# A change to a kernel

A Trainium2 kernel in raw Bass. Each change is traced through the code before it is run; then its result is given, and at the end why.

## The inputs

From the reference program:

~~~python
kernel_name = 'mk_prb_d2_jaxref_r8_58c9eb'
~~~

The reference program's inputs, by name, type and shape:

~~~text
L0_attn_hidden_states: float32 [2, 1024, 128]
L0_attn_q_w: float32 [768, 128]
L0_attn_k_w: float32 [768, 128]
L0_attn_v_w: float32 [192, 128]
L0_attn_a_w: float32 [6, 128]
L0_attn_b_w: float32 [6, 128]
L0_attn_g_w: float32 [192, 128]
L0_attn_o_w: float32 [128, 192]
L0_attn_conv_q_w: float32 [768, 4]
L0_attn_conv_k_w: float32 [768, 4]
L0_attn_conv_v_w: float32 [192, 4]
L0_attn_A_log: float32 [6]
L0_attn_dt_bias: float32 [6]
L0_attn_norm_weight: float32 [192]
L0_ffn_Wqkv: float32 [6, 128, 3072]
L0_ffn_q_scale: float32 [6, 64]
L0_ffn_k_scale: float32 [6, 64]
L0_ffn_Wo: float32 [6, 1024, 128]
L0_ffn_ln_g: float32 [6, 128]
L0_ffn_ln_b: float32 [6, 128]
L0_ffn_W1: float32 [6, 128, 682]
L0_ffn_b1: float32 [6, 682]
L0_ffn_W2: float32 [6, 341, 128]
L0_ffn_b2: float32 [6, 128]
L1_attn_Wq: float32 [128, 128]
L1_attn_bq: float32 [128]
L1_attn_Wk: float32 [128, 128]
L1_attn_bk: float32 [128]
L1_attn_Wv: float32 [128, 128]
L1_attn_bv: float32 [128]
L1_attn_Wo: float32 [128, 128]
L1_attn_bo: float32 [128]
L1_ffn_col_emb: float32 [16, 128]
L1_ffn_gate_w1: float32 [128, 64]
L1_ffn_gate_b1: float32 [64]
L1_ffn_gate_w2: float32 [64, 16]
L1_ffn_gate_b2: float32 [16]
L1_ffn_W_cols: float32 [16, 128, 32]
L1_ffn_b_cols: float32 [16, 32]
L1_ffn_proj_w: float32 [512, 128]
L1_ffn_proj_b: float32 [128]
L1_ffn_ln_g: float32 [128]
L1_ffn_ln_b: float32 [128]
~~~

## The kernel

This version passes the check below. Parts that the changes do not touch are left out, as marked.

~~~python
from contextlib import ExitStack
from dataclasses import dataclass
import numpy as np
import concourse.bass as bass
from concourse import mybir
F32 = mybir.dt.float32
BF16 = mybir.dt.bfloat16
I32 = mybir.dt.int32
ALU = mybir.AluOpType
ACT = mybir.ActivationFunctionType
AX = mybir.AxisListType.X
P = 128
BATCH, SEQ, D = 2, 1024, 128
NT = BATCH * SEQ // P
TB = SEQ // P
NEG = -1e30
EXP_MAX = 87.0
def buffers(nc, ctx):
    taken = []
    def sb(name, shape, dt=F32):
        return ctx.enter_context(nc.sbuf_tensor(name, shape, dt))
    def ps(name, shape, dt=F32):
        return ctx.enter_context(nc.psum_tensor(name, shape, dt))
    def sem(name):
        taken.append(nc.alloc_semaphore(name))
        return taken[-1]
# ... lines 27 to 45 left out
        last = eng.tensor_tensor(y, tmp, y, ALU.mult)
# ... lines 47 to 49 left out
def normalise(nc, x, xn, xnT, ident, tag, begin_loads):
    GT = 4
    with ExitStack() as ctx:
        sb, ps, sem = buffers(nc, ctx)
# ... lines 54 to 91 left out
def gated_delta(nc, x, xn, ident, identb, dram, load_inputs):
    with ExitStack() as ctx:
        sb, ps, sem = buffers(nc, ctx)
# ... lines 95 to 98 left out
        logdecay = sb("logdecay", [P, NT, GH])
        decay = sb("decay", [P, 3, NT, GH])
        rinv = sb("rinv", [P, 2 * GH, NT])
        cleared = sem("cleared")
        with ExitStack() as first:
# ... lines 104 to 110 left out
            tri = wsb("d_tri", [P, 3, P])
# ... lines 112 to 117 left out
            with nc.Block() as block:
# ... lines 119 to 122 left out
                def _(pool):
                    pool.memset(xnT[:, :, 0:KCONV - 1], 0.0)
                    pool.memset(vT[:], 0.0).then_inc(cleared, 1)
                    pool.wait_ge(cleared, 1)
# ... lines 127 to 132 left out
GH, HK, HV, KCONV = 6, 128, 32, 4
# ... lines 134 to 136 left out
LEVELS = 7
FIRST, LAST = 4, LEVELS - 1
BLK = 1 << FIRST
# ... lines 140 to 143 left out
AMT = 4
def delta_inputs(nc, ident, xnT, qT, kT, vT, gate, beta, rinv, decay, weights):
    beta, logdecay = beta
    with ExitStack() as ctx:
        sb, ps, sem = buffers(nc, ctx)
        w_qkv, w_abg, w_conv, dt_bias, a_log, tri, w_ld = weights
# ... lines 150 to 164 left out
        sums = norms[1]
        init = sem("d_init")
# ... lines 167 to 185 left out
        def rows(f):
# ... lines 187 to 195 left out
        def _(pe):
            pe.wait_ge(w_ld, 96)
            pe.wait_ge(init, 1)
            with pe.Fori(0, BATCH) as b:
                for f in range(NBLK):
# ... lines 201 to 209 left out
                    if f >= 2:
# ... lines 211 to 215 left out
                        for c in range(SEQ // 512):
                            mm = pe.matmul(norms[c][0:2 * GH, :], unit[:, 2 * GH - 1 - head:4 * GH - 1 - head],
                                           sqd[f % 2][:, 512 * c:512 * c + 512], start=(head == 0), stop=(head == 2 * GH - 1),
                                           skip_group_check=True)
# ... lines 220 to 238 left out
        def _(act):
            act.wait_ge(init, 1)
            act.wait_ge(w_ld, 96)
            with act.Fori(0, BATCH) as b:
# ... lines 243 to 265 left out
                for c in range(2):
                    last = act.activation(ssqT[:, bass.ds(b, 1), 512 * c:512 * c + 512].rearrange("p a t -> p (a t)"),
                                          norms[c][0:2 * GH, :], ACT.Copy)
                last.then_inc(norm_rdy, 1)
            for t in range(NT):
                act.wait_ge(z_done, t + 1)
                act.activation(gate[:, t, :], zp[t % 2][:, 2 * GH:2 * GH + VD], ACT.Silu)
                act.activation(zab[:, t, :], zp[t % 2][:, 0:2 * GH], ACT.Copy).then_inc(z_rdy, 1)
            act.wait_ge(z_rdy, NT)
            act.wait_ge(gate_step, 1)
            act.activation(beta[:], beta[:], ACT.Exp, scale=-1.0).then_inc(act_step, 1)
            act.activation(a_log[:], a_log[:], ACT.Exp).then_inc(act_step, 1)
            act.wait_ge(gate_step, 3)
            act.activation(e1[:], s1[:], ACT.Exp, scale=-1.0).then_inc(act_step, 1)
            act.wait_ge(sums_done, 1)
            act.activation(decay[:].rearrange("p a t h -> p (a t h)"), sums[:, 0:3 * SMALL], ACT.Exp).then_inc(act_step, 1)
            act.wait_ge(act_step, 4)
        @block.vector
        def _(dve):
            dve.memset(unit[:], 0.0).then_inc(unit_rdy, 1)
            dve.wait_ge(unit_rdy, 1)
            dve.memset(unit[:, 2 * GH - 1:2 * GH], 1.0).then_inc(init, 1)
# ... lines 288 to 292 left out
            with dve.Fori(0, BATCH) as b:
                for f in range(NBLK):
                    i = b * NBLK + f
                    m = rows(f)
# ... lines 297 to 314 left out
            def over(row):
                return row[:].rearrange("p (o h) -> p o h", o=1).to_broadcast([P, NT, GH])
            dve.wait_ge(z_rdy, NT)
            step(dve.tensor_scalar(beta[:], zab[:, :, GH:2 * GH], -EXP_MAX, None, ALU.max))
            step(dve.tensor_tensor(za[:], zab[:, :, 0:GH], over(dt_bias), ALU.add))
# ... lines 320 to 330 left out
            step(dve.scalar_tensor_tensor(pl[:], pl[:], 2.0, za[:], ALU.mult, ALU.add))
            step(dve.scalar_tensor_tensor(logdecay[:], pl[:], -1.0, over(a_log), ALU.mult, ALU.mult))
            assert steps == GATE_G - 1
            step(dve.tensor_scalar(logdecay[:], logdecay[:], NEG, None, ALU.max))
            step(dve.tensor_scalar(beta[:], beta[:], 1.0, None, ALU.add))
            step(dve.reciprocal(beta[:], beta[:]))
        @block.gpsimd
        def _(pool):
            pool.wait_ge(ssq_rdy, 1)
            flat = rinv[:].rearrange("p f t -> p (f t)")
            rsqrt(pool, flat, ssq[:], rs_tmp[:], 0.0, 1e-6, rinv_step, 0, tick["pool"])
            pool.wait_ge(rinv_step, RSQRT_STEPS)
            pool.tensor_scalar(rinv[:, 0:GH, :], rinv[:, 0:GH, :], float(HK) ** -0.5, None, ALU.mult).then_inc(rinv_rdy, 1)
            pool.wait_ge(rinv_rdy, 1)
def delta_chunks(nc, spare, ident, identb, kqT, vT, gate, beta, logdecay, rinv, decay, dram):
    with ExitStack() as ctx:
# ... lines 347 to 353 stand in the diff
        minus = sb("c_minus", [P, NT, GH])
# ... lines 355 to 370 stand in the diff
        kn = carved(0, GH, P)
        bv = [carved(GH * P + VD * i, GH, HV) for i in range(2)]
        out = [carved(GH * P + VD * (2 + i), GH, HV) for i in range(2)]
# ... lines 374 to 394 stand in the diff
        def place(m):
            return m % BATCH, m % BATCH * TB + m // BATCH
        def tokens(m):
            b, t = place(m)
# ... lines 399 to 423 stand in the diff
            return bass.AP(tensor=matrix.tensor, offset=0, ap=[[BLK * (P + 1), PROBS], [P, BLK], [1, BLK]])
# ... lines 425 to 441 stand in the diff
                    sp.wait_ge(bm_ld, 16 * (m - 1))
                sp.dma_start(rows_of(lower_out[m % 2]), amt[m % AMT][:, :, 0, :]).then_inc(ao_done, 16)
                sp.wait_ge(ao_done, 16 * (m + 1))
                if m >= 2:
                    sp.wait_ge(bx_rdy, m - 1)
                sp.dma_start(bm[m % 2][:], diagonal_of(lower_out[m % 2])).then_inc(bm_ld, 16)
# ... lines 448 to 460 stand in the diff
                    blocks_in(m + 1)
                inverses_back(m)
        @block.tensor
        def _(pe):
            def turn_values(m):
                if has(m - 2):
                    pe.wait_ge(kn_rdy, 2 * (m - 2) + 1)
                else:
                    pe.wait_ge(gt_rdy, 2 * (m + 2) + 1)
                for c, (c0, cn) in enumerate(VB):
                    mm = pe.transpose(g_ps[1][:, c0:c0 + cn], vT[0:cn, c, tokens(m)], ident[0:cn, 0:cn])
                mm.then_inc(v_done, 1)
            def turn_keys(m, a):
                if has(m + 4):
                    pe.wait_ge(gt_rdy, 2 * (m + 4) + a + 1)
                elif has(m + 3):
                    pe.wait_ge(amt_rdy, PAIRS * (m + 3) + a + 2)
                elif a == 0 and has(m + 1):
                    pe.wait_ge(bv_rdy, m + 2)
                else:
                    pe.wait_ge(kn_rdy, 2 * m - 1 + a)
                for k in range(HALF):
                    mm = pe.transpose(heads(g_ps[1 - a])[:, k, :], kqT[:, 0, HALF * a + k, tokens(m)], ident[:])
                mm.then_inc(kT_done, 1)
            def decays(m, a):
                pe.wait_ge(m1_rdy, m + 1)
                if m >= 1:
                    pe.wait_ge(amt_rdy, PAIRS * (m - 1) + a + 2)
                bank = heads(g_ps[1 - a])
                pe.matmul(bank, identb[:], causal[:].rearrange("p (o t) -> p o t", o=1).to_broadcast([P, HALF, P]),
                          start=True, stop=False, skip_group_check=True)
                pe.matmul(bank, tri[:, 1, :], m1[:, half(a), :], start=False, stop=True, skip_group_check=True)\
                  .then_inc(gam_done, 1)
            def products(m, p):
                if p == 0:
                    pe.wait_ge(gt_rdy, 2 * m + 2)
                    if m >= 4:
                        pe.wait_ge(kn_rdy, 2 * (m - 4) + 2)
                elif p == 1 and m >= 2:
                    pe.wait_ge(bv_rdy, m - 1)
                elif p == 2:
                    pe.wait_ge(amt_rdy, PAIRS * m + 1)
                for k in range(2):
                    h = 2 * p + k
# ... lines 505 to 547 stand in the diff
                if p == 0 and m >= 1:
                    pe.wait_ge(s_rdy, m)
                    pe.wait_ge(o_rdy, m)
                for h in (2 * p, 2 * p + 1):
                    for a in range(2):
                        mm = pe.matmul(s_ps[:, VD * a + HV * h:VD * a + HV * h + HV], kqT[:, a, h, tokens(m)], state[b][:, h, :],
                                       start=True, stop=True, skip_group_check=True)
# ... lines 555 to 561 stand in the diff
                mm.then_inc(x_done, 1)
            def to_state(m, p):
                pe.wait_ge(x_rdy, m + 1)
                pe.wait_ge(kn_rdy, 2 * m + 2)
                for h in (2 * p, 2 * p + 1):
                    pe.matmul(s_ps[:, VD + HV * h:VD + HV * h + HV], kn[:, h, :], xd[:, h, :], start=True, stop=True, skip_group_check=True)
                    mm = pe.matmul(s_ps[:, HV * h:HV * h + HV], amt[m % AMT][:, h, 1, :], xs[:, h, :], start=True, stop=True,
                                   skip_group_check=True)
                mm.then_inc(od_done, 1)
# ... lines 571 to 629 stand in the diff
                    act.wait_ge(od_done, PAIRS * m)
                act.activation(kn[:, half(a), :], heads(g_ps[1 - a]), ACT.Copy).then_inc(kn_rdy, 1)
            def decay_factors(m, a):
                act.wait_ge(gam_done, 2 * m + a + 1)
# ... lines 634 to 657 stand in the diff
                t = place(m)[1]
                po = s_ps[:, 0:2 * VD].rearrange("p (a h v) -> p a h v", a=2, h=GH)
                dve.wait_ge(po_done, PAIRS * m + PAIRS)
                if m >= 2:
                    dve.wait_ge(out_rdy, m - 1)
                dve.tensor_tensor(out[m % 2], po[:, 1], per_head(decay[:, 0], m, HV), ALU.mult)
                if m >= 1:
                    dve.wait_ge(x_done, 2 * m)
                dve.wait_ge(bv_rdy, m + 1)
                for h in range(GH):
                    last = dve.scalar_tensor_tensor(rhs[:, h, :], po[:, 0, h, :], minus[:, t, h:h + 1], bv[m % 2][:, h, :], ALU.mult, ALU.add)
                last.then_inc(r_rdy, 1)
            def solution(m):
                x = heads(s_ps, HV, GH)
                dve.wait_ge(x_done, 2 * m + 2)
                if m >= 1:
                    dve.wait_ge(od_done, PAIRS * m)
                dve.tensor_copy(xs, x)
                dve.tensor_tensor(xd[:], x, per_head(fade, m, HV), ALU.mult).then_inc(x_rdy, 1)
            def advance(m):
                b = place(m)[0]
                dve.wait_ge(od_done, PAIRS * m + PAIRS)
                dve.wait_ge(s_dec, m + 1)
                dve.wait_ge(r_rdy, m + 1)
                dve.tensor_tensor(state[b][:], heads(s_ps, HV, GH, VD), state[b][:], ALU.add).then_inc(s_rdy, 1)
                dve.tensor_tensor(out[m % 2], heads(s_ps, HV, GH), out[m % 2], ALU.add).then_inc(o_rdy, 1)
            def take_values(m):
                dve.wait_ge(v_done, m + 1)
                if m >= 2:
                    dve.wait_ge(r_rdy, m - 1)
                dve.tensor_tensor(bv[m % 2], heads(g_ps[1], HV, GH), per_head(unnorm, m, HV), ALU.mult).then_inc(bv_rdy, 1)
            def weigh(m, p):
                dve.wait_ge(kq_done, PAIRS * m + p + 1)
# ... lines 691 to 699 stand in the diff
                    both = gt[:, h:h + 1, :].to_broadcast([P, 2, P])
# ... lines 701 to 721 stand in the diff
            dve.tensor_tensor(gain[:], gain[:], r_k, ALU.mult).then_inc(small_rdy, 1)
# ... lines 723 to 767 stand in the diff
            def block_inverse(m, lo, hi):
                mine = bx[m % 2]
                def step(ins, k):
                    ins.then_inc(bx_step, 1)
                    pool.wait_ge(bx_step, (2 * BLK - 1) * m + k)
                if lo == 0:
# ... lines 774 to 780 stand in the diff
                    factor = bm[m % 2][:, j, j + 1:BLK].rearrange("p (i o) -> p i o", o=1).to_broadcast([PROBS, n, w])
                    step(pool.tensor_tensor(bt[:, 0:n, 0:w], factor, mine[:, j:j + 1, 0:w].to_broadcast([PROBS, n, w]), ALU.mult), 2 * j + 2)
                    last = pool.tensor_tensor(mine[:, j + 1:BLK, 0:w], mine[:, j + 1:BLK, 0:w], bt[:, 0:n, 0:w], ALU.subtract)
                    step(last, 2 * j + 3)
                if hi == BLK - 1:
                    pool.sem_inc(bx_rdy, 1)
            def fade_state(m):
                b = place(m)[0]
                pool.wait_ge(po_done, PAIRS * m + PAIRS)
                if m >= 2:
                    pool.wait_ge(s_rdy, m - 1)
                pool.tensor_tensor(state[b][:], state[b][:], per_head(decay[:, 2], m, HV), ALU.mult).then_inc(s_dec, 1)
            def gated(m):
                t = place(m)[1]
                tile = gate[:, t, :].rearrange("p (h v) -> p h v", h=GH)
                pool.wait_ge(o_rdy, m + 1)
                pool.tensor_tensor(tile, out[m % 2], tile, ALU.mult).then_inc(out_rdy, 1)
            r_q = rinv[:, 0:GH, :].rearrange("p h (t o) -> p t h o", o=1).to_broadcast([P, NT, GH, HV])
            gates = gate[:].rearrange("p t (h v) -> p t h v", h=GH)
            pool.tensor_tensor(gates, gates, r_q, ALU.mult).then_inc(scaled, 1)
            pool.wait_ge(small_rdy, 4)
            pool.wait_ge(scaled, 1)
            for s in range(-3, UNITS + 1):
                if has(s - 1):
                    fade_state(s - 1)
                if has(s + 2):
                    block_inverse(s + 2, 0, BLK - 1)
                if has(s - 1):
                    gated(s - 1)
def delta_outputs(nc, x, ident, og, dram):
    PAIR, QUAD = 2, 4
    with ExitStack() as ctx:
        sb, ps, sem = buffers(nc, ctx)
# ... lines 814 to 820 left out
        tp = [ps(f"o_tp{i}", [P, PAIR, len(VB), P]) for i in range(3)]
        yp = [ps(f"o_yp{i}", [P, QUAD, D]) for i in range(NT // QUAD)]
        x_ld, w_ld, wo_rdy, ms_rdy, rs_rdy, tp_done, oT_rdy, y_done, x_rdy, tick = (sem("o_" + s) for s in (
            "x_ld", "w_ld", "wo_rdy", "ms_rdy", "rs_rdy", "tp_done", "oT_rdy", "y_done", "x_rdy", "tick"))
        block = ctx.enter_context(nc.Block())
        @block.sync
        def _(sp):
            sp.dma_start(wo[:], dram["d_wo"]).then_inc(w_ld, 16)
            for c, (c0, cn) in enumerate(VB):
                sp.dma_start(nw[0:cn, c:c + 1], dram["d_nw"][:, c0:c0 + cn].rearrange("o d -> d o")).then_inc(w_ld, 16)
            sp.dma_start(x[:], dram["x"].rearrange("(t p) d -> p t d", p=P)).then_inc(x_ld, 16)
        @block.vector
        def _(dve):
# ... lines 834 to 840 left out
            for t in range(NT):
                dve.wait_ge(y_done, QUAD * (t // QUAD) + QUAD)
                dve.scalar_tensor_tensor(x[:, t, :], yp[t // QUAD][:, t % QUAD, :], rstd[:, t:t + 1], x[:, t, :], ALU.mult, ALU.add)\
                   .then_inc(x_rdy, 1)
            dve.wait_ge(x_rdy, NT)
# ... lines 846 to 885 left out
def delta_constants():
    r, t = np.arange(P)[:, None], np.arange(P)[None, :]
    tri = np.stack([r <= t, r > t, np.ones((P, P), bool)], 1).astype(np.float32)
    causal = np.where(t < r, np.float32(NEG), np.float32(0))
    blocks = np.stack([(r // (2 * n) == t // (2 * n)) & (t % (2 * n) >= n) & (r % (2 * n) < n)
# ... lines 891 to 901 left out
DEPTH, HEADS, DH, WIN = 6, 16, 64, 32
# ... lines 903 to 916 left out
GT = 4
# ... lines 918 to 927 left out
def local_layers(nc, x, h0, ident, identb, dram):
    with ExitStack() as ctx:
        sb, ps, sem = buffers(nc, ctx)
# ... lines 931 to 967 left out
        const_ld = sem("l_const_ld")
        w_ld = [sem(f"l_w_ld{i}") for i in range(2)]
        tab_ld = [sem(f"l_tab_ld{i}") for i in range(2)]
        init = sem("l_init")
# ... lines 972 to 978 left out
        v_done, v_rdy, vw_rdy = (sem("l_" + s) for s in ("v_done", "v_rdy", "vw_rdy"))
        pT_done, pT_rdy, pv_done, oS_rdy, oT_done, oT_rdy, y_done, h_rdy = (sem("l_" + s) for s in (
            "pT_done", "pT_rdy", "pv_done", "oS_rdy", "oT_done", "oT_rdy", "y_done", "h_rdy"))
        x_done, x_rdy, st_rdy, mv_rdy, var_rdy, xn_rdy, xnT_done, xnT_rdy = (sem("l_" + s) for s in (
            "x_done", "x_rdy", "st_rdy", "mv_rdy", "var_rdy", "xn_rdy", "xnT_done", "xnT_rdy"))
        g_done, gl_rdy, a_done, u_rdy, f_done, f_rdy, edge_rdy, side_rdy = (sem("l_" + s) for s in (
# ... lines 985 to 998 left out
        def has(m):
            return 0 <= m < TILES
        @block.sync
        def _(sp):
            def weights(layer, part):
                c0, c1 = WPARTS[part]
                sp.dma_start(wts[layer % 2][:, c0:c1], dram["l_wts"][layer, :, c0:c1]).then_inc(w_ld[layer % 2], 16)
            def tables(layer):
                sp.dma_start(tab[layer % 2][:], dram["l_tables"]).then_inc(tab_ld[layer % 2], 16)
# ... lines 1008 to 1044 left out
        def _(pe):
# ... lines 1046 to 1102 left out
            def values(m):
# ... lines 1104 to 1118 left out
                for pair in range(HP):
                    for wd in range(NWIN):
                        for e in range(2):
# ... lines 1122 to 1126 left out
                            last = pe.matmul(O[e][WIN * wd:WIN * wd + WIN, DH * pair:DH * pair + DH],
                                             pT[r, pair, WIN * wd:WIN * wd + WIN], keys, start=True, stop=True,
                                             skip_group_check=True)
# ... lines 1130 to 1374 left out
        def _(dve):
# ... lines 1376 to 1405 left out
            def sums(m):
                dve.wait_ge(e_rdy, m + 1)
                dve.tensor_reduce(rs[m % 2][:].rearrange("p (e a) -> p e a", e=2), pn[m % 2][:].rearrange("p a e k -> p e a k"), AX,
                                  ALU.add).then_inc(rs_sum, 1)
                dve.wait_ge(rs_sum, m + 1)
                dve.reciprocal(rs[m % 2][:], rs[m % 2][:]).then_inc(rs_rdy, 1)
# ... lines 1412 to 1474 left out
            def result(k):
                g = k % 4
                part = x[:, GT * g:GT * g + GT, :].rearrange("p a d -> p (a d)")
# ... lines 1478 to 1526 left out
        def _(pool):
# ... lines 1528 to 1530 left out
            def scale(m):
# ... lines 1532 to 1606 left out
def local_layer_constants():
    half = np.arange(0, DH, 2, dtype=np.float32)
# ... lines 1609 to 1613 left out
    scale = np.concatenate([base[None, :] ** power[:, None]] * 2, -1).astype(np.float32)
# ... lines 1615 to 1621 left out
    mask = np.where(out | first, np.float32(NEG), np.float32(0))
# ... lines 1623 to 1638 left out
AH, AD = 16, D // 16
SPAN = 3 * P
QUADS, GROUP = 4, 4
VW, VS = 32, 16
RING = 3
def windowed_attention(nc, x, xn, xnT, ident, dram, load_mixture):
    with ExitStack() as ctx:
        sb, ps, sem = buffers(nc, ctx)
# ... lines 1647 to 1651 left out
        mask = sb("a_mask", [P, SPAN])
# ... lines 1653 to 1659 left out
        inv = sb("a_inv", [P, AH])
        on = sb("a_on", [P, D])
# ... lines 1662 to 1670 left out
        AHEAD, BANKS = 2, 3
# ... lines 1672 to 1678 left out
        t_ps = [ps(f"a_t{i}", [P, 512]) for i in range(BANKS)]
# ... lines 1680 to 1683 left out
        def has(t):
            return 0 <= t < NT
# ... lines 1686 to 1697 left out
        def _(pe):
# ... lines 1699 to 1729 left out
            def values(t, quads):
# ... lines 1731 to 1734 left out
                for j in quads:
                    for a in range(lo, hi + 1):
                        for g in range(GROUP):
                            h = GROUP * j + g
                            q0 = P * (1 - a)
                            mm = pe.matmul(o_ps[VW * g:VW * g + VW, P * j:P * j + P], v[:, t + a, VS * h:VS * h + VW],
                                           pT[(t + a) % RING][:, h, q0:q0 + P], start=(a == lo), stop=(a == hi),
                                           skip_group_check=True)
# ... lines 1743 to 1763 left out
            for c in range(NC):
                if c >= 2:
                    pe.wait_ge(v_rdy, c - 1)
                for k in range(4):
                    t = 4 * c + k
                    mm = pe.matmul(t_ps[c % 2][:, P * k:P * k + P], xnT[:, P * t:P * t + P], w[:, 2 * QUADS, :], start=True, stop=True,
                                   skip_group_check=True)
# ... lines 1771 to 1805 left out
        def _(act):
            act.wait_ge(bq_rdy, 1)
            for c in range(NC):
                for j in range(QUADS):
                    act.wait_ge(proj_done, 2 * (c * QUADS + j) + 1)
                    act.activation(qT[:, j, 512 * c:512 * c + 512], proj_ps[2 * (j % 2)][:], ACT.Identity, bias=bias_q[:, j:j + 1],
                                   scale=float(AD) ** -0.5).then_inc(q_rdy, 1)
# ... lines 1813 to 1836 left out
        def _(dve):
# ... lines 1838 to 1852 left out
            def divide(t):
                heads = m_ps[:].rearrange("q (h e) -> q h e", h=AH)
# ... lines 1855 to 1892 left out
        def _(pool):
# ... lines 1894 to 1896 left out
            def clear(t, j):
                lo, hi = near(t)
                heads = slice(GROUP * j, GROUP * j + GROUP)
                pool.wait_ge(p_rdy, AH * t + GROUP * j + GROUP)
                if lo == -1:
                    part = pT[t % RING][:, heads, 0:P]
                    last = pool.affine_select(out=part, in_=part, pattern=[[0, GROUP], [1, P]], compare_op=ALU.is_ge, fill=0.0,
                                              base=0, channel_multiplier=-1)
                if hi == 1:
                    part = pT[t % RING][:, heads, 2 * P:3 * P]
# ... lines 1907 to 1921 left out
def attention_constants():
    i, j = np.arange(P)[:, None], np.arange(P)[None, :]
    mask = np.stack([j < i, np.zeros((P, P), bool), j > i], 1)
# ... lines 1925 to 1942 left out
def mixture_weights(nc, ctx, dram):
    sb, ps, sem = buffers(nc, ctx)
# ... lines 1945 to 1949 left out
    rows = sb("m_rows", [P, 3, D])
# ... lines 1951 to 1961 left out
def column_mixture(nc, x, xn, xnT, ident, dram, mixture):
    with ExitStack() as ctx:
        sb, ps, sem = buffers(nc, ctx)
        w, pw, gw1, gw2, bcol = mixture.w, mixture.pw, mixture.gw1, mixture.gw2, mixture.bcol
        rows, emb, spread, order, loaded = mixture.rows, mixture.emb, mixture.spread, mixture.order, mixture.loaded
# ... lines 1967 to 1998 left out
        def over(small, n):
            return small.rearrange("p (t o) -> p t o", o=1).to_broadcast([P, small.shape[1], n])
# ... lines 2001 to 2015 left out
            def columns(g):
                for c in range(CB):
                    project(NG + g * CB + c, w[:, P * c:P * c + P], P, g)
# ... lines 2019 to 2212 left out
        sb, ps, sem = buffers(nc, ctx)
        x = sb("x", [P, NT, D])
        xn = sb("xn", [P, NT, D])
        ident = sb("ident", [P, P])
# ... lines 2217 to 2244 left out
    tri, causal, blocks = delta_constants()
# ... lines 2246 to 2264 left out
    dram = {k: nc.dram_tensor("in_" + k, a.shape, mybir.dt.from_np(a.dtype), kind="ExternalInput").ap() for k, a in arrays.items()}
# ... lines 2266 to 2269 left out
~~~

## The check

Each version is built for the chip and then run in the instruction-level simulator with its race detector on. The run must end, and the outputs must be finite and agree with the reference within bounds. A version can fail by a data race, a semaphore race, a deadlock, NaN or inf, wrong values, a read of memory that it has not written, or a refusal by the build. The simulator fills memory that was never written with NaN and refuses most reads of bytes that still belong to an earlier tile.

## Change 1, to the kernel above

~~~diff
--- before.py
+++ after.py
@@ -347,7 +347,8 @@
         sb, ps, sem = buffers(nc, ctx)
         tri = sb("c_tri", [P, 3, P])
         causal = sb("c_causal", [P, P], BF16)
-        blocks = sb("c_blocks", [P, LAST - FIRST, P], BF16)
+        blocks = sb("c_blocks", [P, P], BF16)
+        second = sb("c_second", [P, 2])
         gain = sb("c_gain", [P, NT, GH])
         fade = sb("c_fade", [P, NT, GH])
         unnorm = sb("c_unnorm", [P, NT, GH])
@@ -355,16 +356,19 @@
         m1 = sb("c_m1", [P, GH, P])
         gt = sb("c_gt", [P, GH, P])
         amt = [sb(f"c_amt{i}", [P, GH, 2, P]) for i in range(AMT)]
-        atm = [sb(f"c_atm{i}", [P, GH, P]) for i in range(LAST - FIRST)]
-        inv = [sb(f"c_inv{i}", [P, GH, P]) for i in range(2)]
+        inv16 = [sb(f"c_inv16_{i}", [P, GH, BLK]) for i in range(2)]
+        ic = [sb(f"c_ic{i}", [P, GH, 2 * BLK]) for i in range(2)]
+        icT = [sb(f"c_icT{i}", [P, GH, 2 * BLK]) for i in range(2)]
+        u4 = sb("c_u4", [P, GH, 2 * BLK])
+        u5 = sb("c_u5", [P, GH, 2 * BLK])
+        u6 = sb("c_u6", [P, GH, P // 2])
+        upper = sb("c_upper", [P // 2, GH, P // 2])
         invT = [sb(f"c_invT{i}", [P, GH, P]) for i in range(2)]
-        u = sb("c_u", [P, GH, P // 2])
         eye = sb("c_eye", [PROBS, BLK, BLK])
         bm = [sb(f"c_bm{i}", [PROBS, BLK, BLK]) for i in range(2)]
         bx = [sb(f"c_bx{i}", [PROBS, BLK, BLK]) for i in range(2)]
         bt = sb("c_bt", [PROBS, BLK, BLK])
         lower_out = [nc.dram_tensor(f"c_lower_out{i}", (GH, P + 1, P), F32).ap() for i in range(2)]
-        first_in = [nc.dram_tensor(f"c_first_in{i}", (GH, P + 1, P), F32).ap() for i in range(2)]
         state = [sb(f"c_state{i}", [P, GH, HV]) for i in range(BATCH)]
         def carved(at, n, width):
             return spare[:, at:at + n * width].rearrange("p (h v) -> p h v", h=n)
@@ -374,21 +378,23 @@
         rhs = carved(GH * P + VD * 4, GH, HV)
         xs = carved(GH * P + VD * 5, GH, HV)
         xd = sb("c_xd", [P, GH, HV])
-        level_ps = [ps(f"c_level{a}", [P, 512]) for a in range(2)]
-        t_ps = [ps(f"c_tps{a}", [P, 512]) for a in range(2)]
+        low_ps = ps("c_low", [P, 512])
+        left_ps = ps("c_left", [P, 512])
         g_ps = [ps(f"c_gps{i}", [P, 512]) for i in range(2)]
         s_ps = ps("c_sps", [P, 512])
-        (const_ld, small_rdy, scaled, init, cleared, m1_rdy, v_done, bv_rdy, gam_done, gt_rdy, kq_done, amt_rdy, atm_rdy,
-         ao_done, bm_ld, bx_step, bx_rdy, xo_done, inv_ld,
-         u_done, u_rdy, w_done, t_rdy, ttf_rdy, tt_done, tt_rdy, kT_done, kn_rdy, po_done, r_rdy, x_done, x_rdy,
+        (const_ld, small_rdy, scaled, init, m1_rdy, v_done, bv_rdy, gam_done, gt_rdy, kq_done, amt_rdy,
+         ao_done, bm_ld, bx_step, bx_rdy, ic_step, ic_rdy,
+         u_done, u_rdy, w_done, t_rdy, up_rdy, tt_rdy, ttf_rdy, kT_done, kn_rdy, po_done, r_rdy, x_done, x_rdy,
          od_done, s_dec, s_rdy, o_rdy, out_rdy) = (sem("c_" + s) for s in (
-            "const_ld small_rdy scaled init cleared m1_rdy v_done bv_rdy gam_done gt_rdy kq_done amt_rdy atm_rdy "
-            "ao_done bm_ld bx_step bx_rdy xo_done inv_ld "
-            "u_done u_rdy w_done t_rdy ttf_rdy tt_done tt_rdy kT_done kn_rdy po_done r_rdy x_done x_rdy "
+            "const_ld small_rdy scaled init m1_rdy v_done bv_rdy gam_done gt_rdy kq_done amt_rdy "
+            "ao_done bm_ld bx_step bx_rdy ic_step ic_rdy "
+            "u_done u_rdy w_done t_rdy up_rdy tt_rdy ttf_rdy kT_done kn_rdy po_done r_rdy x_done x_rdy "
             "od_done s_dec s_rdy o_rdy out_rdy").split())
+        inv_ld = [sem(f"c_inv_ld{i}") for i in range(2)]
         UNITS = BATCH * TB
         HALF = GH // 2
         PAIRS = GH // 2
+        TILE = 2 * BLK
         block = ctx.enter_context(nc.Block())
         def has(m):
             return 0 <= m < UNITS
@@ -399,25 +405,10 @@
             return slice(P * t, P * t + P)
         def half(a):
             return slice(HALF * a, HALF * a + HALF)
+        def strip(g):
+            return slice(TILE * g, TILE * g + TILE)
         def heads(bank, n=P, k=HALF, at=0):
             return bank[:, at:at + k * n].rearrange("p (h t) -> p h t", h=k)
-        def pieces(a):
-            return heads(level_ps[a], P // 2)
-        def corrections(a):
-            return heads(level_ps[a], P // 2, HALF, HALF * P // 2)
-        def columns(x, l, odd):
-            lead = " ".join("abc"[:len(x.shape) - 1])
-            x = x.rearrange(f"{lead} (n e s) -> {lead} n e s", e=2, s=1 << l)
-            return x[..., odd, :]
-        def blocked(x, l):
-            lead = " ".join("abc"[:len(x.shape) - 1])
-            return x.rearrange(f"{lead} (n s) -> {lead} n s", s=1 << l)
-        def at_level(m, l, a):
-            return 2 * (LAST - FIRST + 1) * m + 2 * (l - FIRST) + a + 1
-        def at_turn(m, l, a):
-            return 2 * (LAST - FIRST + 1) * m + 2 * (l - FIRST + 1) + a + 1
-        def at_change(m, l, a):
-            return 2 * (LAST - FIRST) * m + 2 * (l - FIRST) + a + 1
         def rows_of(matrix):
             return bass.AP(tensor=matrix.tensor, offset=0, ap=[[P, P], [(P + 1) * P, GH], [1, P]])
         def diagonal_of(matrix):
@@ -425,17 +416,16 @@
         def per_head(small, m, n):
             t = place(m)[1]
             return small[:, t:t + 1, :].rearrange("p o h -> p h o").to_broadcast([P, GH, n])
+        u4_ps, w4_ps, w4T_ps = heads(low_ps, BLK, GH), heads(left_ps, BLK, GH), heads(left_ps, BLK, GH, GH * BLK)
+        u5_ps, w5_ps, w5T_ps = heads(low_ps, TILE, GH), heads(left_ps, TILE, GH), heads(left_ps, TILE, GH, GH * TILE)
+        u6_ps, w6_ps = heads(low_ps, P // 2, GH), heads(left_ps, P // 2, GH)
         @block.sync
         def _(sp):
             sp.dma_start(tri[:], dram["d_tri"]).then_inc(const_ld, 16)
             sp.dma_start(causal[:], dram["d_causal"]).then_inc(const_ld, 16)
-            sp.dma_start(blocks[:], dram["d_blocks"][:, FIRST:LAST, :]).then_inc(const_ld, 16)
+            sp.dma_start(blocks[:], dram["d_blocks"][:, FIRST, :]).then_inc(const_ld, 16)
             sp.dma_start(eye[:], dram["ident"][0:BLK, 0:BLK].rearrange("(o i) c -> o i c", o=1).broadcast_to([PROBS, BLK, BLK]))\
               .then_inc(const_ld, 16)
-            sp.wait_ge(cleared, 1)
-            for i in range(2):
-                sp.dma_start(rows_of(first_in[i]), inv[0][:]).then_inc(xo_done, 16)
-            sp.wait_ge(xo_done, 32)
             def blocks_in(m):
                 sp.wait_ge(amt_rdy, PAIRS * m + PAIRS)
                 if m >= 2:
@@ -448,13 +438,9 @@
             def inverses_back(m):
                 sp.wait_ge(bx_rdy, m + 1)
                 if m >= 2:
-                    sp.wait_ge(inv_ld, 16 * (m - 1))
-                sp.dma_start(diagonal_of(first_in[m % 2]), bx[m % 2][:]).then_inc(xo_done, 16)
-                sp.wait_ge(xo_done, 32 + 16 * (m + 1))
-                if m >= 2:
-                    sp.wait_ge(u_done, at_level(m - 2, LAST, 1))
-                    sp.wait_ge(tt_done, at_turn(m - 2, LAST - 1, 1))
-                sp.dma_start(inv[m % 2][:], rows_of(first_in[m % 2])).then_inc(inv_ld, 16)
+                    sp.wait_ge(ic_rdy, m - 1)
+                for h in range(GH):
+                    sp.dma_start(inv16[m % 2][:, h, :], bx[m % 2][P // BLK * h:P // BLK * (h + 1), :, :]).then_inc(inv_ld[m % 2], 16)
             blocks_in(0)
             for m in range(UNITS):
                 if has(m + 1):
@@ -505,43 +491,53 @@
                     mm = pe.matmul(g_ps[p % 2][:, 2 * P * k:2 * P * k + 2 * P], kqT[:, 0, h, tokens(m)], kqT[:, :, h, tokens(m)],
                                    start=True, stop=True, skip_group_check=True)
                 mm.then_inc(kq_done, 1)
-            def lower(m, l, a):
-                if l < LAST:
-                    pe.wait_ge(atm_rdy, (LAST - FIRST) * m + l - FIRST + 1)
-                if l == FIRST:
-                    pe.wait_ge(inv_ld, 16 * (m + 1))
-                    if m >= 1:
-                        pe.wait_ge(ttf_rdy, 2 * (m - 1) + a + 1)
-                else:
-                    pe.wait_ge(t_rdy, at_change(m, l - 1, a))
-                for k in range(HALF):
-                    h, bank = HALF * a + k, pieces(a)
-                    if l < LAST:
-                        mm = pe.matmul(bank[:, k, :], atm[l - FIRST][:, h, :], columns(inv[m % 2][:, h, :], l, 0), start=True, stop=True,
+            def lower4(m):
+                pe.wait_ge(ic_rdy, m + 1)
+                for h in range(GH):
+                    for g in range(P // TILE):
+                        r = strip(g)
+                        mm = pe.matmul(u4_ps[r, h, :], amt[m % AMT][r, h, 0, r], ic[m % 2][r, h, 0:BLK], start=True, stop=True,
                                        skip_group_check=True)
-                    else:
-                        mm = pe.matmul(bank[P // 2:P, k, :], amt[m % AMT][0:P // 2, h, 0, P // 2:P], inv[m % 2][0:P // 2, h, 0:P // 2],
+                mm.then_inc(u_done, 1)
+            def left4(m):
+                pe.wait_ge(u_rdy, 3 * m + 1)
+                pe.wait_ge(ttf_rdy, m)
+                for h in range(GH):
+                    for g in range(P // TILE):
+                        r = strip(g)
+                        pe.matmul(w4_ps[r, h, :], icT[m % 2][r, h, :], u4[r, h, 0:BLK], start=True, stop=True, skip_group_check=True)
+                        mm = pe.matmul(w4T_ps[r, h, :], u4[r, h, :], icT[m % 2][r, h, BLK:TILE], start=True, stop=True,
+                                       skip_group_check=True)
+                mm.then_inc(w_done, 1)
+            def lower5(m):
+                pe.wait_ge(t_rdy, 2 * m + 1)
+                for h in range(GH):
+                    for g in (0, 2):
+                        mm = pe.matmul(u5_ps[strip(g + 1), h, :], amt[m % AMT][strip(g), h, 0, strip(g + 1)], ic[m % 2][strip(g), h, :],
                                        start=True, stop=True, skip_group_check=True)
                 mm.then_inc(u_done, 1)
-            def turn_inverse(m, l, a):
-                if l < FIRST:
-                    pe.wait_ge(inv_ld, 16 * (m + 1))
-                else:
-                    pe.wait_ge(t_rdy, at_change(m, l, a))
-                for k in range(HALF):
-                    mm = pe.transpose(heads(t_ps[a])[:, k, :], inv[m % 2][:, HALF * a + k, :], ident[:])
-                mm.then_inc(tt_done, 1)
-            def left(m, l, a):
-                pe.wait_ge(u_rdy, at_level(m, l, a))
-                pe.wait_ge(tt_rdy, at_turn(m, l - 1, a))
-                for k in range(HALF):
-                    h = HALF * a + k
-                    w = corrections(a)
-                    if l < LAST:
-                        mm = pe.matmul(w[:, k, :], invT[m % 2][:, h, :], u[:, h, :], start=True, stop=True, skip_group_check=True)
-                    else:
-                        mm = pe.matmul(w[0:P // 2, k, :], u[P // 2:P, h, :], invT[m % 2][P // 2:P, h, P // 2:P], start=True, stop=True,
-                                       skip_group_check=True)
+            def left5(m):
+                pe.wait_ge(u_rdy, 3 * m + 2)
+                for h in range(GH):
+                    pe.matmul(w5_ps[strip(1), h, :], icT[m % 2][strip(1), h, :], u5[strip(1), h, :], start=True, stop=True,
+                              skip_group_check=True)
+                    for g in (0, 2):
+                        mm = pe.matmul(w5T_ps[strip(g), h, :], u5[strip(g + 1), h, :], icT[m % 2][strip(g + 1), h, :],
+                                       start=True, stop=True, skip_group_check=True)
+                mm.then_inc(w_done, 1)
+            def lower6(m):
+                pe.wait_ge(t_rdy, 2 * m + 2)
+                pe.wait_ge(up_rdy, m + 1)
+                for h in range(GH):
+                    mm = pe.matmul(u6_ps[P // 2:P, h, :], amt[m % AMT][0:P // 2, h, 0, P // 2:P], upper[:, h, :], start=True, stop=True,
+                                   skip_group_check=True)
+                mm.then_inc(u_done, 1)
+            def left6(m):
+                pe.wait_ge(u_rdy, 3 * m + 3)
+                pe.wait_ge(tt_rdy, m + 1)
+                for h in range(GH):
+                    mm = pe.matmul(w6_ps[0:P // 2, h, :], u6[P // 2:P, h, :], invT[m % 2][P // 2:P, h, P // 2:P], start=True, stop=True,
+                                   skip_group_check=True)
                 mm.then_inc(w_done, 1)
             def from_state(m, p):
                 b = place(m)[0]
@@ -555,7 +551,7 @@
                 mm.then_inc(po_done, 1)
             def solve(m, a):
                 pe.wait_ge(r_rdy, m + 1)
-                pe.wait_ge(ttf_rdy, 2 * m + a + 1)
+                pe.wait_ge(ttf_rdy, m + 1)
                 for h in range(HALF * a, HALF * a + HALF):
                     mm = pe.matmul(s_ps[:, HV * h:HV * h + HV], invT[m % 2][:, h, :], rhs[:, h, :], start=True, stop=True,
                                    skip_group_check=True)
@@ -571,59 +567,68 @@
             pe.wait_ge(const_ld, 64)
             pe.wait_ge(init, 1)
             for s in range(-3, UNITS + 1):
-                for p in range(PAIRS):
-                    if has(s + 2):
-                        products(s + 2, p)
+                if has(s):
+                    lower4(s)
+                if has(s + 2):
+                    products(s + 2, 0)
+                if has(s - 1):
+                    from_state(s - 1, 0)
+                if has(s):
+                    left4(s)
+                for p in (1, 2):
                     if has(s - 1):
                         from_state(s - 1, p)
+                if has(s):
+                    lower5(s)
+                if has(s + 2):
+                    products(s + 2, 1)
+                if has(s):
+                    left5(s)
+                if has(s + 2):
+                    products(s + 2, 2)
+                for a in range(2):
+                    if has(s - 1):
+                        solve(s - 1, a)
+                if has(s):
+                    lower6(s)
                 if has(s + 3):
                     decays(s + 3, 0)
-                for a in range(2):
-                    if has(s):
-                        turn_inverse(s, FIRST - 1, a)
+                if has(s - 1):
+                    turn_keys(s - 1, 0)
+                if has(s):
+                    left6(s)
                 if has(s + 3):
                     decays(s + 3, 1)
-                for a in range(2):
-                    if has(s):
-                        lower(s, FIRST, a)
+                if has(s - 1):
+                    turn_keys(s - 1, 1)
+                for p in range(PAIRS):
                     if has(s - 1):
-                        turn_keys(s - 1, a)
-                for a in range(2):
-                    if has(s):
-                        left(s, FIRST, a)
-                    if has(s - 1):
-                        solve(s - 1, a)
-                for a in range(2):
-                    if has(s):
-                        lower(s, FIRST + 1, a)
-                        turn_inverse(s, FIRST, a)
-                    if has(s - 1):
-                        to_state(s - 1, a)
-                for a in range(2):
-                    if has(s):
-                        left(s, FIRST + 1, a)
-                    if a == 0 and has(s - 1):
-                        to_state(s - 1, 2)
+                        to_state(s - 1, p)
                 if has(s + 1):
                     turn_values(s + 1)
-                for a in range(2):
-                    if has(s):
-                        lower(s, LAST, a)
-                        turn_inverse(s, FIRST + 1, a)
-                for a in range(2):
-                    if has(s):
-                        left(s, LAST, a)
         @block.scalar
         def _(act):
-            def keep_lower(m, l, a):
-                rows = slice(0, P) if l < LAST else slice(P // 2, P)
-                act.wait_ge(u_done, at_level(m, l, a))
-                act.activation(u[rows, half(a), :], pieces(a)[rows], ACT.Copy).then_inc(u_rdy, 1)
-            def keep_turned(m, l, a):
-                act.wait_ge(tt_done, at_turn(m, l, a))
-                if l < FIRST and m >= 2:
+            def keep_lower4(m):
+                act.wait_ge(u_done, 3 * m + 1)
+                act.activation(u4[:, :, 0:BLK], u4_ps, ACT.Copy, scale=second[:, 1:2]).then_inc(u_rdy, 1)
+            def keep_upper(m):
+                act.wait_ge(t_rdy, 2 * m + 1)
+                act.activation(upper[strip(0), :, 0:TILE], ic[m % 2][strip(0)], ACT.Copy)
+                act.activation(upper[strip(1), :, TILE:2 * TILE], ic[m % 2][strip(1)], ACT.Copy).then_inc(up_rdy, 1)
+            def keep_lower5(m):
+                act.wait_ge(u_done, 3 * m + 2)
+                for g in (1, 3):
+                    last = act.activation(u5[strip(g)], u5_ps[strip(g)], ACT.Copy)
+                last.then_inc(u_rdy, 1)
+            def keep_diagonal(m):
+                if m >= 2:
                     act.wait_ge(x_done, 2 * (m - 1))
-                act.activation(invT[m % 2][:, half(a), :], heads(t_ps[a]), ACT.Copy).then_inc(tt_rdy, 1)
+                for g in range(P // TILE):
+                    last = act.activation(invT[m % 2][strip(g), :, strip(g)], icT[m % 2][strip(g)], ACT.Copy)
+                last.then_inc(tt_rdy, 1)
+            def keep_lower6(m):
+                act.wait_ge(u_done, 3 * m + 3)
+                act.activation(u6[P // 2:P], u6_ps[P // 2:P], ACT.Copy).then_inc(u_rdy, 1)
             def keep_keys(m, a):
                 act.wait_ge(kT_done, 2 * m + a + 1)
                 if m >= 1:
@@ -634,24 +639,22 @@
                 if m >= 1:
                     act.wait_ge(amt_rdy, PAIRS * m)
                 act.activation(gt[:, half(a), :], heads(g_ps[1 - a]), ACT.Exp).then_inc(gt_rdy, 1)
+            act.wait_ge(init, 1)
             for s in range(-3, UNITS + 1):
+                if has(s):
+                    keep_lower4(s)
+                    keep_upper(s)
+                    keep_lower5(s)
+                    keep_diagonal(s)
+                    keep_lower6(s)
                 if has(s + 3):
                     decay_factors(s + 3, 0)
-                for a in range(2):
-                    if has(s):
-                        keep_turned(s, FIRST - 1, a)
+                if has(s - 1):
+                    keep_keys(s - 1, 0)
                 if has(s + 3):
                     decay_factors(s + 3, 1)
-                for a in range(2):
-                    if has(s):
-                        keep_lower(s, FIRST, a)
-                    if has(s - 1):
-                        keep_keys(s - 1, a)
-                for l in range(FIRST + 1, LAST + 1):
-                    for a in range(2):
-                        if has(s):
-                            keep_lower(s, l, a)
-                            keep_turned(s, l - 1, a)
+                if has(s - 1):
+                    keep_keys(s - 1, 1)
         @block.vector
         def _(dve):
             def residual(m):
@@ -691,9 +694,8 @@
                 dve.wait_ge(gt_rdy, 2 * m + 2)
                 if m >= AMT:
                     dve.wait_ge(od_done, PAIRS * (m - AMT + 1))
-                    dve.wait_ge(atm_rdy, (LAST - FIRST) * (m - AMT + 1))
                     dve.wait_ge(ao_done, 16 * (m - AMT + 1))
-                    dve.wait_ge(u_done, at_level(m - AMT, LAST, 1))
+                    dve.wait_ge(u_done, 3 * (m - AMT + 1))
                 t = place(m)[1]
                 for k in range(2):
                     h = 2 * p + k
@@ -701,21 +703,42 @@
                     last = dve.scalar_tensor_tensor(amt[m % AMT][:, h], g_ps[p % 2][:, 2 * P * k:2 * P * k + 2 * P].rearrange("p (a t) -> p a t", a=2),
                                                     gain[:, t, h:h + 1], both, ALU.mult, ALU.mult)
                 last.then_inc(amt_rdy, 1)
-            def change(m, l, a):
-                dve.wait_ge(w_done, at_level(m, l, a))
-                w = corrections(a)
-                if l < LAST:
-                    part = columns(inv[m % 2][:, half(a), :], l, 0)
-                    dve.tensor_tensor(part, part, blocked(w, l), ALU.subtract).then_inc(t_rdy, 1)
-                else:
-                    part = invT[m % 2][0:P // 2, half(a), P // 2:P]
-                    dve.tensor_tensor(part, part, w[0:P // 2], ALU.subtract).then_inc(ttf_rdy, 1)
+            def build(m):
+                dve.wait_ge(inv_ld[m % 2], 16 * GH * (m // 2 + 1))
+                for e in range(2):
+                    last = dve.tensor_scalar(ic[m % 2][:, :, BLK * e:BLK * e + BLK], inv16[m % 2][:], second[:, e:e + 1], None, ALU.mult)
+                last.then_inc(ic_step, 1)
+                dve.wait_ge(ic_step, m + 1)
+                dve.transpose(icT[m % 2][:].rearrange("p h c -> p (h c)"), ic[m % 2][:].rearrange("p h c -> p (h c)")).then_inc(ic_rdy, 1)
+            def change4(m):
+                dve.wait_ge(w_done, 3 * m + 1)
+                part = ic[m % 2][:, :, 0:BLK]
+                dve.tensor_tensor(part, part, w4_ps, ALU.subtract)
+                part = icT[m % 2][:, :, BLK:TILE]
+                dve.tensor_tensor(part, part, w4T_ps, ALU.subtract).then_inc(t_rdy, 1)
+            def change5(m):
+                dve.wait_ge(w_done, 3 * m + 2)
+                dve.tensor_scalar(upper[strip(1), :, 0:TILE], w5_ps[strip(1)], -1.0, None, ALU.mult)
+                for g in (0, 2):
+                    last = dve.tensor_scalar(invT[m % 2][strip(g), :, strip(g + 1)], w5T_ps[strip(g)], -1.0, None, ALU.mult)
+                last.then_inc(t_rdy, 1)
+            def change6(m):
+                dve.wait_ge(w_done, 3 * m + 3)
+                dve.tensor_scalar(invT[m % 2][0:P // 2, :, P // 2:P], w6_ps[0:P // 2], -1.0, None, ALU.mult).then_inc(ttf_rdy, 1)
+            def over(mask):
+                return mask.rearrange("p (o t) -> p o t", o=1).to_broadcast([P, GH, P])
+            def sums(m):
+                if m >= 1:
+                    dve.wait_ge(gam_done, 2 * m)
+                dve.tensor_tensor(m1[:], over(tri[:, 0, :]), per_head(logdecay, m, P), ALU.mult).then_inc(m1_rdy, 1)
             r_k = rinv[:, GH:2 * GH, :].rearrange("p h t -> p t h")
-            dve.memset(inv[0][:], 0.0).then_inc(cleared, 1)
             dve.tensor_tensor(gain[:], beta[:], r_k, ALU.mult).then_inc(small_rdy, 1)
             for b in range(BATCH):
-                last = dve.memset(state[b][:], 0.0)
-            last.then_inc(init, 1)
+                dve.memset(state[b][:], 0.0)
+            for i in range(2):
+                dve.memset(invT[i][:], 0.0)
+            dve.memset(u4[:], 0.0)
+            dve.memset(upper[:], 0.0)
             dve.tensor_scalar(minus[:], decay[:, 0], -1.0, None, ALU.mult)
             dve.reciprocal(unnorm[:], r_k).then_inc(small_rdy, 1)
             dve.wait_ge(small_rdy, 2)
@@ -723,45 +746,36 @@
             dve.wait_ge(small_rdy, 3)
             dve.tensor_tensor(fade[:], gain[:], decay[:, 1], ALU.mult).then_inc(small_rdy, 1)
             dve.wait_ge(small_rdy, 4)
-            def over(mask):
-                return mask.rearrange("p (o t) -> p o t", o=1).to_broadcast([P, GH, P])
-            def sums(m):
-                if m >= 1:
-                    dve.wait_ge(gam_done, 2 * m)
-                dve.tensor_tensor(m1[:], over(tri[:, 0, :]), per_head(logdecay, m, P), ALU.mult).then_inc(m1_rdy, 1)
-            def level(m, l):
-                dve.wait_ge(amt_rdy, PAIRS * m + PAIRS)
-                if m >= 1:
-                    dve.wait_ge(u_done, at_level(m - 1, l, 1))
-                dve.tensor_tensor(atm[l - FIRST][:], amt[m % AMT][:, :, 0, :], over(blocks[:, l - FIRST, :]), ALU.mult).then_inc(atm_rdy, 1)
             dve.wait_ge(const_ld, 64)
+            dve.tensor_reduce(second[:, 0:1], blocks[:], AX, ALU.max).then_inc(small_rdy, 1)
+            dve.wait_ge(small_rdy, 5)
+            dve.tensor_scalar(second[:, 1:2], second[:, 0:1], -1.0, 1.0, ALU.mult, ALU.add).then_inc(init, 1)
+            dve.wait_ge(init, 1)
             sums(0)
             for s in range(-3, UNITS + 1):
-                for p in range(PAIRS):
-                    if has(s + 2):
-                        weigh(s + 2, p)
+                if has(s + 2):
+                    weigh(s + 2, 0)
+                if has(s):
+                    change4(s)
                 if has(s - 1):
                     residual(s - 1)
-                for a in range(2):
-                    if has(s):
-                        change(s, FIRST, a)
+                if has(s + 2):
+                    weigh(s + 2, 1)
+                if has(s):
+                    change5(s)
+                if has(s + 2):
+                    weigh(s + 2, 2)
                 if has(s - 1):
                     solution(s - 1)
-                if has(s + 1):
-                    level(s + 1, FIRST)
-                for a in range(2):
-                    if has(s):
-                        change(s, FIRST + 1, a)
+                if has(s):
+                    change6(s)
+                if has(s + 4):
+                    sums(s + 4)
                 if has(s - 1):
                     advance(s - 1)
                 if has(s + 1):
                     take_values(s + 1)
-                    level(s + 1, FIRST + 1)
-                if has(s + 4):
-                    sums(s + 4)
-                for a in range(2):
-                    if has(s):
-                        change(s, LAST, a)
+                    build(s + 1)
             dve.wait_ge(out_rdy, UNITS)
         @block.gpsimd
         def _(pool):
@@ -774,7 +788,7 @@
                     pool.wait_ge(const_ld, 64)
                     pool.wait_ge(bm_ld, 16 * (m + 1))
                     if m >= 2:
-                        pool.wait_ge(xo_done, 32 + 16 * (m - 1))
+                        pool.wait_ge(inv_ld[m % 2], 16 * GH * (m // 2))
                     step(pool.tensor_copy(mine[:], eye[:]), 1)
                 for j in range(lo, hi):
                     n, w = BLK - 1 - j, j + 1
~~~

### Trace

1. Hunks in order.
   - Buffers: `blocks` shrinks to `[P, P]`. `atm`, `inv`, `u` and `first_in` go. `second`, `inv16`, `ic`, `icT`, `u4`, `u5`, `u6` and `upper` come.
   - PSUM: `level_ps` and `t_ps` (4 banks) become `low_ps` and `left_ps` (2 banks).
   - Semaphores: `cleared`, `atm_rdy`, `xo_done`, `tt_done` go. `ic_step`, `ic_rdy`, `up_rdy` and two `inv_ld` come.
   - SP: zero fill is removed; six DMAs per unit go from `bx` to `inv16`.
   - PE: `lower4/left4` to `lower6/left6`, a new loop order, and `ttf_rdy` counted once per unit.
   - ACT: `keep_*` functions and a new order.
   - DVE: `build`, `change4/5/6`, more memsets, `second`, a new order.
   - Pool: the `bx` reuse wait.

2. Space. Per partition 6144+6144+1536+256 bytes go; about 768+1536+1536+768+768+1536+1536 come. SBUF and bank use both fall. `u6_ps` is 6*64 = 384 columns, `w5_ps`+`w5T_ps` 192+192 = 384, `w4` pair 192; each fits 512.

3. DMA `inv16[m % 2][:, h, :]` from `bx[m % 2][8h:8h+8, :, :]`. The destination is [128,16], the source [8,16,16]; both hold 2048 elements, and flattened row 16n+i matches block n, row i. Does the unequal shape matter? The Trainium skill's DMA page picks the engine count from a divisor of both sides' slowest dims, here 8 of 128 and 8, so differing dims are expressible. Whether the builder objects is not printed. Source partitions come from dim 0 alone, so the addressing is sound.

4. `inv_ld` counts. Six DMAs give 96 = 16*GH per unit. `build(0)` waits 96 on `inv_ld[0]`, `build(1)` 96 on `inv_ld[1]`, `build(2)` 192, `build(15)` 96*8 = 768. Can a later unit fill an earlier wait? `inverses_back(m)` waits `ic_rdy >= m - 1`, which `build(m-2)` raises after its own full wait, so one unit is in flight per semaphore. That also protects `inv16`. Pool's wait `16 * GH * (m // 2)` is 96 for m=2: unit 0's reads of `bx[0]` have landed. Closed.

5. `second`. `blocks` at FIRST is 1 where t%32>=16 and r%32<16 inside one 32-block, so the row maximum is 1 for r%32<16. Column 1 is the complement. The reduce raises `small_rdy` to 5, awaited before the next read; Pool's `small_rdy >= 4` needs only the first four ordered increments. `init` follows the memsets of `state`, `invT`, `u4`, `upper`, and PE and ACT wait on it. `const_ld` is still four DMAs = 64.

6. `build`: the two products put X1 in columns 0:16 of first-half rows and X2 in 16:32 of second-half rows. The `ic_step >= m + 1` wait precedes `dve.transpose`. That op works in 32×32 blocks, so each (strip, head) block is transposed in place: `icT` is the per-block transpose that is wanted.

7. Level 4. `amt[...,0,:]` serves as lhsT and holds A transposed. `u4_ps` = A·[X1;0]; scaling by `second[:,1:2]` leaves [0; A21X1]. `w4` = ic·u4 = [0; X2A21X1], subtracted from columns 0:16. `w4T` uses all 32 `u4` columns; 16:32 are the memset zeros, so rows 16..31 are zero. `icT[:, 16:32]` receives the matching transpose. Values agree.

8. Level 5. `u5` at strips 1 and 3 is A21·X. `w5` at strip 1 and `w5T` at strips 0 and 2 are the product and its transpose. `upper` gets X in strips 0 and 1, minus w5 at [strip 1, 0:32]; [strip 0, 32:64] stays zero. `invT` gets diagonals and minus w5T at (0,1), (2,3).

9. Level 6. `u6` = A[64:,0:64]·upper. `w6` = u6ᵀ·invT[64:,64:], and its negative lands in `invT[0:64, :, 64:128]`. The strip (3,2) block and the lower-left stay zero from the memset. `solve` multiplies by invTᵀ, the inverse. Values agree.

10. PE tiles: do different row tiles write one bank × quadrant together? `lower4`/`left4` use row g to column g; `lower5` 0→1, 2→3; `left5` 1→1, 1→0, 3→2; level 6 uses 64-row halves. Within each burst every quadrant has one row tile, and waits separate bursts. Start positions 0/32/64/96 match operands. Each matmul is a finished `start=True` product, so cleared bits lose no sum.

11. `low_ps` and `left_ps` reuse. `lower5` waits `t_rdy >= 2m+1`, after `u_rdy` and `w_done`, so ACT's read ended. `left5` inherits that, so `change4`'s read of `left_ps` ended. `lower6` waits `2m+2`. `left4(m)` waits `ttf_rdy >= m`. `lower4(m+1)` waits `ic_rdy >= m+2`, raised after `change6(m)`. No bank collision remains.

12. SBUF reuse. `upper`: ACT writes [strip 1, 32:64] before `keep_lower5`, whose increment leads through `left5` to `change5`, so both writers are ordered. `lower6(m-1)` ended before `lower4(m)` raised `u_done`. `invT`: `keep_diagonal` waits `x_done >= 2(m-1)`; for `change5`, `solve(m-2)` precedes `left5(m)` on PE, and the Trainium skill states matmuls complete in program order. `amt`: `u_done >= 3(m-3)` covers `lower6(m-4)`. `ic`/`icT`: `build(m+2)` follows `change6(m)`, hence all PE and ACT readers.

13. `g_ps` under the new order. `decays(s+3,0)` waits `weigh(s+2,1)`; `turn_keys(s-1,0)` then waits `gt_rdy 2(s+3)+1`. `turn_values(s+1)` waits `kn_rdy 2(s-1)+1`. `products(s+2,0)` waits the previous keys, `p==1` waits `bv_rdy`, `p==2` waits `weigh(s+2,0)`. All hold.

14. Deadlock, s=-1: `weigh(1)` lets SP finish `blocks_in(1)`, then `inverses_back(0)`, using `bx` made in Pool's s=-2; `build(0)` follows. `turn_values(0)` waits `gt_rdy 5`, given by `decays(2,0)` at s=-1.
    Middle s=5: DVE runs weigh 0, `change4`, `residual`, weigh 1, `change5`, weigh 2, `solution`, `change6`, `sums(9)`, `advance`, `take_values`, `build(6)`. PE supplies in the same order: `products(7,0)`, `left4`, `from_state` 0..2, `products(7,1)`, `left5`, `products(7,2)`, `solve(4)`, `left6`, `decays(8,*)`, `to_state`. `decays(8,0)` needs `m1_rdy 9`, raised at s=4. ACT's `keep_lower6(5)` needs `lower6(5)`, ahead of `decays(8,0)` on PE. No cycle.
    Tail s=15: `has(17)`, `has(18)` and `has(16)` are false; the fallback waits in `turn_keys` use earlier counts. s=16 runs unit 15's solution alone.

15. Operand legality. `activation` takes a `[P,1]` scale, which the Trainium skill's ScalarE page allows. PSUM writes are fp32. `change4` reads one PSUM and one SBUF input; `change5` and `change6` have a single PSUM tensor input. The compute operands' partition starts are multiples of 32.

16. No fault found. The riskiest new access is PE and ACT reading `ic`/`icT` while `build` refills them; `change6`'s `w_done >= 3m+3` ahead of `build(m+2)` closes it. Residual doubt is a builder check on the unequal DMA shapes or the transpose. The forecast is a pass.

Verdict before the run: it passes the check (chance of passing: 86 in 100).

### Result

The version passed the check. It also gave the right result on a Trainium2 chip.

## Why change 1 passed

A near version failed with a semaphore race:

~~~text
SemaphoreRace: SP (I-1450) increments semaphore 117:c_inv_ld from 1440 to 1456 and is not ordered after DVE (I-5831)'s wait for it >= 1440, which can be met by SP (I-1442) (incremented it to 1360), SP (I-1443) (incremented it to 1376), SP (I-1444) (incremented it to 1392), SP (I-1445) (incremented it to 1408), SP (I-1446) (incremented it to 1424), SP (I-1447) (incremented it to 1440) and also by SP (I-1443) (incremented it to 1376), SP (I-1444) (incremented it to 1392), SP (I-1445) (incremented it to 1408), SP (I-1446) (incremented it to 1424), SP (I-1447) (incremented it to 1440) and this update: on hardware the wait may pass after either.
~~~

From that version to this one:

~~~diff
--- before.py
+++ after.py
@@ -384,11 +384,12 @@
         s_ps = ps("c_sps", [P, 512])
         (const_ld, small_rdy, scaled, init, m1_rdy, v_done, bv_rdy, gam_done, gt_rdy, kq_done, amt_rdy,
-         ao_done, bm_ld, bx_step, bx_rdy, inv_ld, ic_step, ic_rdy,
+         ao_done, bm_ld, bx_step, bx_rdy, ic_step, ic_rdy,
          u_done, u_rdy, w_done, t_rdy, up_rdy, tt_rdy, ttf_rdy, kT_done, kn_rdy, po_done, r_rdy, x_done, x_rdy,
          od_done, s_dec, s_rdy, o_rdy, out_rdy) = (sem("c_" + s) for s in (
             "const_ld small_rdy scaled init m1_rdy v_done bv_rdy gam_done gt_rdy kq_done amt_rdy "
-            "ao_done bm_ld bx_step bx_rdy inv_ld ic_step ic_rdy "
+            "ao_done bm_ld bx_step bx_rdy ic_step ic_rdy "
             "u_done u_rdy w_done t_rdy up_rdy tt_rdy ttf_rdy kT_done kn_rdy po_done r_rdy x_done x_rdy "
             "od_done s_dec s_rdy o_rdy out_rdy").split())
+        inv_ld = [sem(f"c_inv_ld{i}") for i in range(2)]
         UNITS = BATCH * TB
         HALF = GH // 2
@@ -440,5 +441,5 @@
                     sp.wait_ge(ic_rdy, m - 1)
                 for h in range(GH):
-                    sp.dma_start(inv16[m % 2][:, h, :], bx[m % 2][P // BLK * h:P // BLK * (h + 1), :, :]).then_inc(inv_ld, 16)
+                    sp.dma_start(inv16[m % 2][:, h, :], bx[m % 2][P // BLK * h:P // BLK * (h + 1), :, :]).then_inc(inv_ld[m % 2], 16)
             blocks_in(0)
             for m in range(UNITS):
@@ -704,5 +705,5 @@
                 last.then_inc(amt_rdy, 1)
             def build(m):
-                dve.wait_ge(inv_ld, 16 * GH * (m + 1))
+                dve.wait_ge(inv_ld[m % 2], 16 * GH * (m // 2 + 1))
                 for e in range(2):
                     last = dve.tensor_scalar(ic[m % 2][:, :, BLK * e:BLK * e + BLK], inv16[m % 2][:], second[:, e:e + 1], None, ALU.mult)
@@ -788,5 +789,5 @@
                     pool.wait_ge(bm_ld, 16 * (m + 1))
                     if m >= 2:
-                        pool.wait_ge(inv_ld, 16 * GH * (m - 1))
+                        pool.wait_ge(inv_ld[m % 2], 16 * GH * (m // 2))
                     step(pool.tensor_copy(mine[:], eye[:]), 1)
                 for j in range(lo, hi):
~~~

The most breakable place is the completion count of the six `bx` to `inv16` copies. Each unit adds 6 × 16 = 96, and `build(m)` waits for all of it.

In the near version one `inv_ld` served both parities. `inverses_back(m)` is gated by `sp.wait_ge(ic_rdy, m - 1)`, which needs only `build(m-2)`. Unit 15's copies could therefore be in flight while `build(14)` waited for 96 × 15 = 1440. The message shows this: I-1442 to I-1447 are unit 14's six copies. The wait can also be met by I-1443 to I-1447 plus I-1450, unit 15's, so I-1442's bytes may not have landed.

Here the increment goes to `inv_ld[m % 2]`, and `build` waits `16 * GH * (m // 2 + 1)` on the same one. The next unit of that parity, m + 2, needs `ic_rdy >= m + 1`, which `build(m)` raises after its own wait. At most one unit is thus outstanding per semaphore. Pool's wait is safe likewise: unit m's copies need `bx_rdy`, which Pool raises after it.

The rule is on the skill's DMA page (one semaphore per in-flight slot), and the message shows the case it guards against.

The trace in hindsight. Step 4 decided it: it asks whether a later unit can fill an earlier wait and closes it with `ic_rdy >= m - 1` and the parity split; 96, 192 and 768 recount correctly.

Step 14 is false in "PE supplies in the same order: `products(7,0)`, `left4`, `from_state` 0..2" and "`left6`, `decays(8,*)`": the code issues `from_state(4, 0)` before `left4(5)`, and `decays(8, 0)` before `left6(5)`. No wait turns on it.

Step 16 names the `ic`/`icT` refill as riskiest; the near run points to the count of step 4. The pass settles the doubt of steps 3 and 16 over the builder and the unequal DMA shapes; the chip run was right as well.

To carry over. When one transfer per unit becomes several DMAs on one semaphore, check that the next unit's DMAs are gated behind the wait for the earlier unit or behind the completion of the earlier unit's DMAs, or that each in-flight buffer has its own semaphore.
